# A change to a kernel

A Trainium2 kernel in raw Bass. Each change is traced through the code before it is run; then its result is given, and at the end why.

## The inputs

From the reference program:

~~~python
kernel_name = 'mk_sandwich_d2_jaxref_r8_24cd88'
~~~

The reference program's inputs, by name, type and shape:

~~~text
L0_attn_x: float32 [4, 512, 256]
L0_attn_w_qkv: float32 [6144, 256]
L0_attn_w_o: float32 [256, 2048]
L0_ffn_ln_w: float32 [256]
L0_ffn_ff_ln_w: float32 [256]
L0_ffn_wq: float32 [256, 2048]
L0_ffn_wk: float32 [256, 512]
L0_ffn_wv: float32 [256, 512]
L0_ffn_wo: float32 [2048, 256]
L0_ffn_wg: float32 [256, 16]
L0_ffn_w1: float32 [16, 256, 256]
L0_ffn_w3: float32 [16, 256, 256]
L0_ffn_w2: float32 [16, 256, 256]
L1_attn_ln_q_g: float32 [256]
L1_attn_ln_q_b: float32 [256]
L1_attn_Wq: float32 [256, 256]
L1_attn_bq: float32 [256]
L1_attn_ln_kv_g: float32 [256]
L1_attn_ln_kv_b: float32 [256]
L1_attn_Wkv: float32 [256, 512]
L1_attn_bkv: float32 [512]
L1_attn_ln_h_g: float32 [16]
L1_attn_ln_h_b: float32 [16]
L1_attn_Wo: float32 [256, 256]
L1_attn_bo: float32 [256]
L1_ffn_gate_w: float32 [16, 256]
L1_ffn_w_gate_up: float32 [16, 256, 352]
L1_ffn_w_down: float32 [16, 176, 256]
L1_ffn_shared_gate_up: float32 [256, 704]
L1_ffn_shared_down: float32 [352, 256]
~~~

## The kernel

This version passes the check below. Parts that the changes do not touch are left out, as marked.

~~~python
import numpy as np
from contextlib import ExitStack
import concourse.bass as bass
from concourse import mybir
F32 = mybir.dt.float32
F32R = mybir.dt.float32r
ALU = mybir.AluOpType
ACT = mybir.ActivationFunctionType
AX = mybir.AxisListType
ds = bass.ds
IOA = bass.IndirectOffsetOnAxis
I32 = mybir.dt.int32
U32 = mybir.dt.uint32
P = 128
BATCH, SEQ, DIM = 4, 512, 256
TOKENS = BATCH * SEQ
TILES = TOKENS // P
TB = SEQ // P
KD = DIM // P
# ... lines 20 to 22 left out
A_SCALE = float(1.0 / np.sqrt(A_HD))
NEG = -1e30
EXPERTS, SHARED, TOP_K = 16, 2, 4
M0_HIDDEN, M1_HIDDEN = 256, 176
class Chain:
    def __init__(self, eng, sem):
        self.eng, self.sem, self.n, self.base = eng, sem, 0, 0
# ... lines 30 to 33 left out
    def wait(self, mark=None):
        self.eng.wait_ge(self.sem, self.n + self.base if mark is None else mark)
class Core:
# ... lines 37 to 39 left out
    def sb(self, name, shape, dt=F32):
        return self.ctx.enter_context(self.nc.sbuf_tensor(name, shape, dt))
    def sem(self, name):
        self.sems.append(self.nc.alloc_semaphore(name=name))
        return self.sems[-1]
# ... lines 45 to 48 left out
def attention0(nc, c, w_dram, wo_dram):
    PAIRS = A_HEADS // 2
    U = 2 * BATCH
    with ExitStack() as st:
        def sb(name, shape, dt=F32):
            return st.enter_context(nc.sbuf_tensor(name, shape, dt))
        def pb(name, shape, dt=F32):
            return st.enter_context(nc.psum_tensor(name, shape, dt))
        sem = c.sem
# ... lines 58 to 91 left out
        s_d = sem("a_s_d")
# ... lines 93 to 95 left out
        with nc.Block() as block:
# ... lines 97 to 246 left out
            def _(dve):
# ... lines 248 to 267 left out
                def inverse(i, u):
# ... lines 269 to 271 left out
                    dve.reciprocal(rden[:, slot, :], den[:, slot, :]).then_inc(s_rd, 1)
# ... lines 273 to 317 left out
GROUPS = TILES // TB
def skewed(steps):
    for at in range(GROUPS + max(steps)):
        for level in sorted(steps):
# ... lines 322 to 328 stand in the diff
        def sem(n):
            return c.sem(f"{name}_{n}")
        rows = sb("rows", [P, GROUPS, TB, DIM]) if post else None
        scratch = sb("scratch", [P, 2, DIM])
        sty, stx, stn = sb("sty", [P, TILES, 6]), sb("stx", [P, TILES, 6]), sb("stn", [P, TILES, 6])
        mvy, mvx, mvn = sb("mvy", [P, TILES, 2]), sb("mvx", [P, TILES, 2]), sb("mvn", [P, TILES, 2])
        sdy, sdx, sdn = sb("sdy", [P, TILES]), sb("sdx", [P, TILES]), sb("sdn", [P, TILES])
        rsy, rsx, rsn = sb("rsy", [P, TILES]), sb("rsx", [P, TILES]), sb("rsn", [P, TILES])
        p_t = [st.enter_context(nc.psum_tensor(f"{name}_pt{i}", [P, SEQ], F32)) for i in range(4)]
        final = out_dram is not None
        has_y = residual and x_dram is None
        has_xn = residual and not final
        split = any(isinstance(o[0], tuple) for o in outs)
        def sems(used, *names):
            return [sem(n) if used else None for n in names]
        s_ld, = sems(x_dram is not None, "loaded")
        s_sum = [sem(f"sum_loaded{g}") for g in range(GROUPS)] if acc else None
        part = sb("part", [P, TILES, DIM]) if acc else None
        s_add, = sems(add is not None, "added")
        s_sty, s_mvy, s_sdy, s_rsy, s_yn, s_x = sems(has_y, "stat_y", "mean_y", "std_y", "rstd_y", "y_norm", "x_sum")
        s_stx, s_mvx, s_sdx, s_rsx, s_xn = sems(has_xn, "stat_x", "mean_x", "std_x", "rstd_x", "x_norm")
        s_scr, s_sdn, s_rsn, s_rows = sems(post is not None, "squares", "std_n", "rstd_n", "rows")
        s_sq, s_stn, s_mvn = sems(post == "ln", "norm_of_x", "stat_n", "mean_n")
        s_tr, s_ht = sems(not final, "transposed", "copied")
        s_hi, = sems(split, "high_part")
        s_out, = sems(final, "stored")
        def tiles(g):
            return range(g * TB, (g + 1) * TB)
        def src_rows(t):
            return rows[:, t // TB, t % TB, :] if post else c.XN[:, t, :]
        with nc.Block() as block:
            @block.sync
            def _(sp):
                if x_dram is not None:
                    for g in range(GROUPS):
                        sp.dma_start(c.X[:, g * TB:(g + 1) * TB, :],
                                     x_dram[g].rearrange("(t p) d -> p t d", p=P)).then_inc(s_ld, 16)
                        sp.wait_ge(s_ld, 16 * (g + 1))
                def rows_of(dram, g):
                    return dram[g * SEQ:(g + 1) * SEQ, 0:DIM].rearrange("(t p) d -> p t d", p=P)
                if acc:
# ... lines 370 to 385 stand in the diff
                        sp.dma_start(out_dram[g].rearrange("(t p) d -> p t d", p=P),
                                     c.X[:, g * TB:(g + 1) * TB, :]).then_inc(s_out, 16)
                    sp.wait_ge(s_out, 16 * GROUPS)
            @block.vector
            def _(dve):
# ... lines 391 to 405 left out
                def inverse(sd, ready, rs, done):
                    def do(g):
                        dve.wait_ge(ready, g + 1)
                        dve.reciprocal(rs[:, g * TB:(g + 1) * TB], sd[:, g * TB:(g + 1) * TB]).then_inc(done, 1)
# ... lines 410 to 418 left out
                def copy_out(g):
# ... lines 420 to 438 left out
                    x.then_inc(s_ht, 1)
# ... lines 440 to 460 left out
                skewed(steps)
            @block.gpsimd
# ... lines 463 to 468 stand in the diff
                    if add == "acc":
                        pool.wait_ge(s_sum[g], 32)
                        pool.tensor_tensor(grp(c.Y, g), grp(c.Y, g), grp(part, g), ALU.add).then_inc(s_add, 1)
                    if add == "xn":
                        pool.tensor_tensor(grp(c.XN, g), grp(c.XN, g), grp(c.Y, g), ALU.add).then_inc(s_add, 1)
                if has_y:
                    for g in range(GROUPS):
                        pool.wait_ge(s_yn, g + 1)
                        pool.tensor_tensor(grp(c.X, g), grp(c.X, g), grp(c.Y, g), ALU.add).then_inc(s_x, 1)
            @block.scalar
            def _(act):
                def root(mv, ready, sd, done):
                    def do(g):
                        act.wait_ge(ready, g + 1)
                        a, b = g * TB, (g + 1) * TB
                        act.activation(sd[:, a:b], mv[:, a:b, 1], ACT.Sqrt, bias=c.eps[:, :]).then_inc(done, 1)
                    return do
                def squares(g):
                    if add == "xn" or residual:
                        act.wait_ge(s_add if add == "xn" else s_xn, g + 1)
                    for t in tiles(g):
                        if t >= 2:
                            act.wait_ge(s_scr, t - 1)
                        act.activation(scratch[:, t % 2, :], c.XN[:, t, :], ACT.Square,
                                       accum_out=mvn[:, t, 0:1] if post == "rms" else c.NORM2[:, t:t + 1]).then_inc(s_scr, 1)
                def rms(g):
                    act.wait_ge(s_scr, TB * (g + 1))
                    a, b = g * TB, (g + 1) * TB
                    act.activation(sdn[:, a:b], mvn[:, a:b, 0], ACT.Sqrt, bias=c.eps[:, :],
                                   scale=1.0 / DIM).then_inc(s_sdn, 1)
# ... lines 499 to 503 left out
                def norm(g):
                    act.wait_ge(s_scr, TB * (g + 1))
                    a, b = g * TB, (g + 1) * TB
                    act.activation(c.NORM[:, a:b], c.NORM2[:, a:b], ACT.Sqrt).then_inc(s_sq, 1)
# ... lines 508 to 522 left out
                if post == "rms":
                    steps[11], steps[12], steps[15] = squares, rms, rms_rows
                if post == "ln":
# ... lines 526 to 531 stand in the diff
                    for g in range(GROUPS):
                        pe.wait_ge(s_rows if post else s_xn, g + 1)
                        if g >= 2:
                            pe.wait_ge(s_ht, g - 1)
                        for k in range(KD):
                            for t in tiles(g):
# ... lines 538 to 543 stand in the diff
B_UNITS = B_PAIRS * B_REP
def attention1(nc, c, w_dram, wo_dram, cos_dram, sin_dram):
    ITEMS = 2 * TB
# ... lines 547 to 549 left out
    RING = 8
    VLAG = CLAG + 1
    TOTAL = B_UNITS * ITEMS
    LOADS = {}
# ... lines 554 to 564 left out
    with ExitStack() as st:
        def sb(name, shape, dt=F32):
            return st.enter_context(nc.sbuf_tensor("b_" + name, shape, dt))
        def pb(name):
            return st.enter_context(nc.psum_tensor("b_" + name, [P, SEQ], F32))
        def sem(name):
            return c.sem("b_" + name)
# ... lines 572 to 807 left out
TOP_K = 4
def moe_dense(nc, c, name, experts, hidden, routed, w13_dram, w2_dram, gate_dram, grouped):
    REST = hidden - P
    packed = REST <= 64
    UP = 64
    WG = 3 * P - (16 if packed else 0) if packed else 4 * P
    PAIRS = experts // 2
    U = 2 * BATCH
    with ExitStack() as st:
        def sb(n, shape, dt=F32):
            return st.enter_context(nc.sbuf_tensor(f"{name}_{n}", shape, dt))
        def pb(n):
            return st.enter_context(nc.psum_tensor(f"{name}_{n}", [P, SEQ], F32))
        def sem(n):
            return c.sem(f"{name}_{n}")
# ... lines 823 to 825 left out
        sg = sb("sg", [P, 2, SEQ])
# ... lines 827 to 829 left out
        gw = sb("gw", [P, KD, routed])
        gw_hi, gw_lo = sb("gw_hi", [P, KD, routed], F32R), sb("gw_lo", [P, KD, routed], F32R)
        lg = sb("lg", [P, TILES, routed])
        ex = sb("ex", [P, TILES, routed])
        wt = sb("wt", [P, TILES, experts])
# ... lines 835 to 837 left out
        top, tsum, tinv = sb("top", [P, TILES]), sb("tsum", [P, TILES]), sb("tinv", [P, TILES])
# ... lines 839 to 844 left out
        s_gw, s_gw1, s_lg, s_lgc = sem("gate_w"), sem("gate_split"), sem("logits"), sem("logits_copied")
        s_dl, s_ex, s_rt = sem("shifted"), sem("exps"), sem("route")
        s_d = sem("dve")
# ... lines 848 to 868 left out
        with nc.Block() as block:
# ... lines 870 to 895 left out
                def logits():
                    pe.wait_ge(s_gw1, 2)
                    for t in range(TILES):
                        if t >= 4:
                            pe.wait_ge(s_lgc, t - 3)
                        rep = DIM // routed
                        parts = [[g[:, k, :].rearrange("p (o n) -> p o n", o=1).to_broadcast([P, rep, routed])
                                  for g in (gw_hi, gw_lo)] for k in range(KD)]
                        hts = [[h[:, k, t * P:(t + 1) * P] for h in (c.HT_hi, c.HT_lo)] for k in range(KD)]
                        out = p_y[t % 4][:, 0:DIM].rearrange("p (o n) -> p o n", o=rep)
                        product(pe, out, list(zip(hts, parts))).then_inc(s_lg, 1)
# ... lines 907 to 1001 left out
            def _(dve):
                chain = Chain(dve, s_d)
                def link(ins):
                    chain.add(ins)
                    chain.wait()
# ... lines 1007 to 1025 left out
                def column(x):
                    return x[:, :].rearrange("p (t o) -> p t o", o=1)
# ... lines 1028 to 1066 left out
                def add_y(i, u):
                    n = i * U + u
                    slot, b = u // BATCH, u % BATCH
                    if b == 0:
                        dve.wait_ge(s_ya, n)
                        e = i * 2 + slot
                        dve.tensor_copy(column_of(slot), wt[:, :, ds(e, 1)]).then_inc(s_we, 1)
# ... lines 1074 to 1087 left out
                def before():
# ... lines 1089 to 1092 left out
                    dve.memset(c.Y[:, :, :], 0.0).then_inc(s_z, 1)
# ... lines 1094 to 1100 left out
NB = (TOKENS * TOP_K + EXPERTS * (P - 1)) // P
NBC = NB + 1
ROWS = TOKENS + P
RCOLS = DIM + EXPERTS
# ... lines 1105 to 1112 stand in the diff
    with ExitStack() as st:
        def sb(n, shape, dt=F32):
            return st.enter_context(nc.sbuf_tensor(f"{name}_{n}", shape, dt))
# ... lines 1116 to 1130 stand in the diff
        CHUNKS = 4
        CHUNK = LISTS // CHUNKS
        l_a, l_b = sb("l_a", [P, 2 * CHUNK, P], F32R), sb("l_b", [P, 2 * CHUNK, NBC], F32R)
        pads, slots = sb("pads", [P, NBC]), sb("slots", [P, NBC], U32)
# ... lines 1135 to 1161 stand in the diff
        s_y, s_ye = sem("down"), sem("y_copied")
        iota = cst[:, 0:P]
        def block_numbers():
            return cst[:, 0:NBC].rearrange("p (o b) -> p o b", o=1).to_broadcast([P, CHUNK, NBC])
        def block_of(i):
            return blk[:, i * CHUNK:(i + 1) * CHUNK].rearrange("p (n o) -> p n o", o=1).to_broadcast([P, CHUNK, NBC])
# ... lines 1168 to 1188 stand in the diff
                    for i, lhs in enumerate((ones, tri)):
                        for r in range(TOP_K):
                            x = pe.matmul(p_cnt[i][:, 0:DIM].rearrange("p (e t) -> p e t", e=EXPERTS), lhs[:, :],
                                          hot[:, :, r, :].rearrange("p t e -> p e t"), start=(r == 0), stop=(r == TOP_K - 1))
                        x.then_inc(s_cnt, 1)
                def lists():
                    for i in range(CHUNKS):
                        pe.wait_ge(s_la, i + 1)
                        pe.wait_ge(s_lb, i + 1)
                        for n in range(i * CHUNK, (i + 1) * CHUNK):
                            at = n % (2 * CHUNK)
# ... lines 1200 to 1210 stand in the diff
                def gate_up(b):
                    if b % 4 == 0 and b < EXPERTS:
                        pe.wait_ge(s_wm[b // 4], 16)
# ... lines 1214 to 1216 left out
                    at = weights_at(b)
# ... lines 1218 to 1222 left out
                def turn_a(b):
# ... lines 1224 to 1227 left out
                    pe.transpose(p_a[b % 2][0:REST, P:2 * P], a[:, b % 2, P:hidden], c.ident[:, :]).then_inc(s_ta, 1)
                def down(b, at):
                    pe.wait_ge(s_at, b + 1)
                    if b >= 2:
                        pe.wait_ge(s_ye, b - 1)
                    for m, rows in enumerate((P, REST)):
# ... lines 1234 to 1240 stand in the diff
                turn_x(0)
                turn_x(1)
                at = {0: gate_up(0)}
                for b in range(NB + 1):
# ... lines 1245 to 1248 left out
                    if b < NB:
                        turn_a(b)
                    if b >= 1:
# ... lines 1252 to 1266 stand in the diff
                    if b >= 2:
                        act.wait_ge(s_h, b - 1)
                    if gain is None:
                        x = act.activation(x_t[:, b % 2, :, :].rearrange("p k n -> p (k n)"), p_x[b % 2][:, 0:DIM], ACT.Copy)
                    else:
                        for k in range(KD):
                            x = act.activation(x_t[:, b % 2, k, :], p_x[b % 2][:, k * P:(k + 1) * P], ACT.Copy,
                                               scale=gain[:, k:k + 1])
                    x.then_inc(s_xt, 1)
                def silu(b):
# ... lines 1277 to 1279 left out
                    act.activation(sg[:, b % 2, :], p_h[b % 2][:, 0:hidden], ACT.Silu).then_inc(s_sg, 1)
                def copy_y(b):
                    act.wait_ge(s_y, b + 1)
                    if b >= 4:
                        act.wait_ge(s_acc[b % 2], 16 * (b // 2 - 1))
                    act.activation(ys[:, b % 4, :], p_y[b % 2][:, 0:DIM], ACT.Copy).then_inc(s_ye, 1)
                act.wait_ge(s_cst, 16)
# ... lines 1287 to 1294 stand in the diff
                for b in range(NB + 1):
                    if b + 2 < NB:
                        copy_x(b + 2)
                    if b + 1 < NB:
                        silu(b + 1)
                    if b >= 1:
                        copy_y(b - 1)
# ... lines 1302 to 1328 stand in the diff
            def _(dve):
                chain = Chain(dve, s_d)
                def link(ins):
                    chain.add(ins)
                    chain.wait()
# ... lines 1334 to 1343 stand in the diff
                    shape = [P, TILES, 4, 4]
                    link(dve.tensor_reduce(gmax[:, :, :], grp, AX.X, ALU.max))
                    gt, eq = (cmp[:, i * TILES * 16:(i + 1) * TILES * 16].rearrange("p (t i j) -> p t i j", t=TILES, i=4)
# ... lines 1347 to 1355 left out
                    link(dve.tensor_scalar(grank[:, :, :], grank[:, :, :], 2.0, None, ALU.is_lt))
                    kept = grank[:, :, :].rearrange("p t (g o) -> p t g o", o=1).to_broadcast([P, TILES, 4, n])
                    link(dve.tensor_tensor(grp, grp, kept, ALU.mult))
# ... lines 1359 to 1365 stand in the diff
                    link(dve.tensor_copy(idxf[:, :, :], idx8[:, :, 0:TOP_K]))
                    full = [P, LISTS, EXPERTS]
                    dve.wait_ge(s_cst, 16)
                    numbers = cst[:, 0:EXPERTS].rearrange("p (o e) -> p o e", o=1).to_broadcast(full)
                    chosen = idxf[:, :, :].rearrange("p t (r o) -> p (t r) o", o=1).to_broadcast(full)
                    dve.tensor_tensor(hot[:, :, :, :].rearrange("p t r e -> p (t r) e"), numbers, chosen,
# ... lines 1372 to 1389 stand in the diff
                    link(dve.tensor_tensor_scan(incl[:, :, :].rearrange("p e t -> p (e t)"), seg, p_cnt[0][:, 0:DIM], 0.0,
                                                ALU.mult, ALU.add))
                    more = cmp[:, 0:EXPERTS * 15].rearrange("p (e j) -> p e j", e=EXPERTS)
                    shape = [P, EXPERTS, 15]
                    link(dve.tensor_tensor(more, incl[:, :, TILES - 1:TILES].to_broadcast(shape),
                                           cst[:, M_THR:M_THR + 15].rearrange("p (o j) -> p o j", o=1).to_broadcast(shape), ALU.is_gt))
# ... lines 1396 to 1419 stand in the diff
                    shape = [P, CHUNK, P]
                    dve.tensor_tensor(l_a[:, (i % 2) * CHUNK:(i % 2 + 1) * CHUNK, :],
                                      iota.rearrange("p (o n) -> p o n", o=1).to_broadcast(shape),
# ... lines 1423 to 1431 stand in the diff
                    dve.scalar_tensor_tensor(slots[:, :], p_ix[:, 0:NBC], -1.0, pads[:, :], ALU.add, ALU.add).then_inc(s_slot, 1)
                def block_tables():
                    shape = [P, NBC, EXPERTS]
# ... lines 1435 to 1437 left out
                    link(dve.tensor_reduce(ebp[:, :], view, AX.X, ALU.add))
                    dve.tensor_scalar(w_off[:, :], ebp[:, :], float(WC), float(-WC), ALU.mult, ALU.add).then_inc(s_tab, 1)
# ... lines 1440 to 1447 stand in the diff
                    dve.wait_ge(s_g, b + 1)
                    if b >= 2:
                        dve.wait_ge(s_ta, b - 1)
                    dve.scalar_tensor_tensor(a[:, b % 2, :], sg[:, b % 2, :], gcol[:, b % 4:b % 4 + 1],
                                             p_h[b % 2][:, hidden:HC], ALU.mult, ALU.mult).then_inc(s_a, 1)
                def copy_a(b):
# ... lines 1454 to 1457 left out
                        x = dve.tensor_copy(a_t[:, b % 2, :, :].rearrange("p m n -> p (m n)"), p_a[b % 2][:, 0:2 * P])
                    else:
                        dve.tensor_copy(a_t[:, b % 2, 0, :], p_a[b % 2][:, 0:P])
                        x = dve.tensor_copy(a_t[0:REST, b % 2, 1, :], p_a[b % 2][0:REST, P:2 * P])
                    x.then_inc(s_at, 1)
                dve.memset(sg[:, 0, 0:P], 1.0).then_inc(s_d, 1)
                chain.n += 1
                chain.wait()
                dve.tensor_copy(ones[:, :], sg[:, 0, 0:P]).then_inc(s_one, 1)
                dve.wait_ge(c.s_kept, 16 * c.kept)
                logits_in()
# ... lines 1469 to 1478 stand in the diff
                gate_column(0)
                for b in range(NB):
                    if b + 1 < NB:
# ... lines 1482 to 1484 left out
C_HEADS, C_HD = 16, 16
C_SLOT = 64
C_PAIRS = C_HEADS // 2
def attention2(nc, c, wq_dram, wkv_dram, wo_dram, bias_dram, bo_dram, gain_dram, cos_dram, sin_dram):
# ... lines 1489 to 1500 left out
    with ExitStack() as st:
        def sb(name, shape, dt=F32):
            return st.enter_context(nc.sbuf_tensor("c_" + name, shape, dt))
        def sem(name):
            return c.sem("c_" + name)
        first = st.enter_context(nc.psum_tensor("c_first", [P, 4, SEQ], F32))
        bank = [first[:, i, :] for i in range(4)]
        bank += [st.enter_context(nc.psum_tensor(f"c_bank{i}", [P, SEQ], F32)) for i in range(4, 8)]
        wq, wkv, wo = sb("wq", [P, KD, DIM]), sb("wkv", [P, KD, W2]), sb("wo", [P, KD, DIM])
        bias, bo = sb("bias", [P, 3 * DIM]), sb("bo", [P, DIM])
        gain = sb("gain", [P, 2, C_HD])
# ... lines 1512 to 1529 left out
        s_w, s_z, s_g, s_h = sem("weights"), sem("zeros"), sem("gains"), sem("h_copied")
        s_p, s_z0, s_scaled = sem("times_gain"), sem("first_zeros"), sem("scaled")
        s_tab, s_proj, s_qk, s_ab, s_r, s_sum = (sem(n) for n in ("tables", "proj", "qk", "products", "rotated", "sum"))
        s_cen, s_sq, s_ssq, s_std, s_rs = (sem(n) for n in ("centred", "square", "square_sum", "std", "rstd"))
# ... lines 1534 to 1537 left out
        s_s2, s_ex, s_pv, s_oe = sem("scores_t"), sem("exp"), sem("pv"), sem("o_copied")
# ... lines 1539 to 1672 left out
                    def square(t):
                        n = b * TB + t
                        act.wait_ge(s_cen, n + 1)
                        act.wait_ge(s_ssq, n)
                        act.activation(sq[:, :], qk[:, t, :], ACT.Square).then_inc(s_sq, 1)
# ... lines 1678 to 1882 left out
def sandwich(nc, x, a_w, a_wo, b_w, b_wo, b_cos, b_sin, m0_w, m0_gate, c_wq, c_wkv, c_wo, c_bias, c_bo, c_gain,
             c_cos, c_sin, m1_w13, m1_w2, m1_gate, ident, a_cos, a_sin, a_mask, b_mask, b_rows, before, scales, m_const, zeros,
             out):
    with ExitStack() as st:
        c = Core(nc, st)
        rows0 = nc.dram_tensor("rows0", (ROWS, RCOLS), F32).ap()
        acc0 = [nc.dram_tensor(f"acc0_{i}", (ROWS, DIM), F32).ap() for i in range(2)]
        c.s_zero, c.zeroed = nc.alloc_semaphore(name="scratch_zeroed"), 3
        c.X, c.XN, c.Y = (c.sb(n, [P, TILES, DIM]) for n in ("X", "XN", "Y"))
        c.ident, c.eps = c.sb("ident", [P, P]), c.sb("eps", [P, 1])
        c.NORM, c.NORM2 = c.sb("norm", [P, TILES]), c.sb("norm_squared", [P, TILES])
        c.scales = c.sb("scales", [P, 6, KD])
        ln_w, ff_ln_w, q_g, q_b, kv_g, kv_b = (c.scales[:, i, :] for i in range(6))
# ... lines 1896 to 1909 left out
        with ExitStack() as raw:
            c.HT = raw.enter_context(nc.sbuf_tensor("HT", [P, KD, TOKENS], F32))
# ... lines 1912 to 1928 left out
        with ExitStack() as split:
            c.HT = split.enter_context(nc.sbuf_tensor("HT0", [P, KD, TOKENS], F32))
            wc = KD * 2 * M0_HIDDEN + 2 * DIM
            c.WM = split.enter_context(nc.sbuf_tensor("WM0", [P, EXPERTS * wc], F32))
# ... lines 1933 to 1945 stand in the diff
            norm_stage(nc, c, "n3", add="acc", acc=acc0, post="ln", outs=((c.HTq, q_g, q_b), (c.HTkv, kv_g, kv_b)))
            attention2(nc, c, c_wq, c_wkv, c_wo, c_bias, c_bo, c_gain, c_cos, c_sin)
            c.free_semaphores()
        with ExitStack() as split:
            c.HT_hi, c.HT_lo = (split.enter_context(nc.sbuf_tensor(n, [P, KD, TOKENS], F32R)) for n in ("HT1_hi", "HT1_lo"))
            norm_stage(nc, c, "n4", outs=(((c.HT_hi, c.HT_lo), None, None),))
            c.before = split.enter_context(nc.sbuf_tensor("before1", [P, EXPERTS, EXPERTS], F32))
# ... lines 1953 to 1960 left out
def tables():
    f = np.float32
    pos = np.arange(SEQ, dtype=f)
# ... lines 1964 to 1982 left out
    m_const = np.zeros((P, M_COLS), f)
# ... lines 1984 to 1990 left out
    before = (expert[None, :] < expert[:, None]).astype(f)[None]
# ... lines 1992 to 2022 left out
    gate = np.concatenate([gu[:, :, :n], np.stack([sgu[:, :n], sgu[:, n:2 * n]])])
# ... lines 2024 to 2051 left out
~~~

## The check

Each version is built for the chip and then run in the instruction-level simulator with its race detector on. The run must end, and the outputs must be finite and agree with the reference within bounds. A version can fail by a data race, a semaphore race, a deadlock, NaN or inf, wrong values, a read of memory that it has not written, or a refusal by the build. The simulator fills memory that was never written with NaN and refuses most reads of bytes that still belong to an earlier tile.

## Change 1, to the kernel above

~~~diff
--- before.py
+++ after.py
@@ -322,7 +322,7 @@
             if 0 <= at - level < GROUPS:
                 steps[level](at - level)
 def norm_stage(nc, c, name, x_dram=None, add=None, residual=True, post=None, outs=(), out_dram=None,
-               fetch=None, store=None, keep=None, acc=None):
+               fetch=None, store=None, keep=None, acc=None, gate=None):
     with ExitStack() as st:
         def sb(n, shape, dt=F32):
             return st.enter_context(nc.sbuf_tensor(f"{name}_{n}", shape, dt))
@@ -370,16 +370,16 @@
                     for g in range(GROUPS):
                         for dst, src in zip((c.Y, part), acc):
                             sp.dma_start(dst[:, g * TB:(g + 1) * TB, :], rows_of(src, g)).then_inc(s_sum[g], 16)
+                if gate is not None:
+                    sp.dma_start(c.gw[:, :, :], gate).then_inc(c.s_gw, 16)
                 if keep is not None:
                     for g in range(GROUPS):
                         sp.dma_start(rows_of(keep, g), c.XN[:, g * TB:(g + 1) * TB, :]).then_inc(c.s_kept, 16)
                 if store is not None:
                     for g in range(GROUPS):
-                        fetch(sp, g)
                         sp.wait_ge(s_rows if post else s_xn, g + 1)
                         src = rows[:, g, :, :] if post else c.XN[:, g * TB:(g + 1) * TB, :]
                         sp.dma_start(rows_of(store, g), src).then_inc(c.s_stored, 16)
-                    sp.wait_ge(c.s_stored, 16 * GROUPS)
                 if final:
                     for g in range(GROUPS):
                         sp.wait_ge(s_x, g + 1)
@@ -463,6 +463,9 @@
             def _(pool):
                 def grp(b, g):
                     return b[:, g * TB:(g + 1) * TB, :]
+                if fetch is not None:
+                    for g in range(GROUPS):
+                        fetch(pool, g)
                 for g in range(GROUPS):
                     if add == "y":
                         pool.tensor_tensor(grp(c.Y, g), grp(c.Y, g), grp(c.XN, g), ALU.add).then_inc(s_add, 1)
@@ -526,6 +529,15 @@
                     steps[11], steps[12] = squares, norm
                     steps[13] = root(mvn, s_mvn, sdn, s_sdn)
                 skewed(steps)
+            def logits(pe, g):
+                if g == 0:
+                    pe.wait_ge(c.s_gw, 16)
+                pe.wait_ge(s_ht, g + 1)
+                for t in tiles(g):
+                    for k in range(KD):
+                        x = pe.matmul(c.p_lg[:, t * EXPERTS:(t + 1) * EXPERTS], c.HT[:, k, t * P:(t + 1) * P], c.gw[:, k, :],
+                                      start=(k == 0), stop=(k == 1))
+                x.then_inc(c.s_lg, 1)
             if not final:
                 @block.tensor
                 def _(pe):
@@ -538,6 +550,10 @@
                                 x = pe.transpose(p_t[2 * (g % 2) + k][:, (t % TB) * P:(t % TB + 1) * P],
                                                  src_rows(t)[:, k * P:(k + 1) * P], c.ident[:, :])
                         x.then_inc(s_tr, 1)
+                        if gate is not None and g >= 1:
+                            logits(pe, g - 1)
+                    if gate is not None:
+                        logits(pe, GROUPS - 1)
 B_HEADS, B_KV, B_HD = 32, 8, 64
 B_PAIRS = B_KV // 2
 B_REP = B_HEADS // B_KV
@@ -1105,8 +1121,7 @@
 LISTS = TILES * TOP_K
 M_TRI, M_SEG, M_THR, M_TOK, M_DUMP = P, 2 * P, 4 * P, 4 * P + 16, 5 * P - 96
 M_COLS = M_DUMP + 1
-def moe(nc, c, name, hidden, shared, gate_dram, const_dram, before_dram, rows_dram, acc_dram, w_of, s_wm, shared_dram, gain,
-        grouped):
+def moe(nc, c, name, hidden, const_dram, rows_dram, acc_dram, s_wm, gain, grouped):
     HC = 2 * hidden
     WC = KD * HC + 2 * DIM
     REST = hidden - P
@@ -1116,15 +1131,15 @@
         def sem(n):
             return c.sem(f"{name}_{n}")
         wm = c.WM
-        gw = sb("gw", [P, KD, EXPERTS])
         cst = sb("cst", [P, M_COLS])
+        RING = 8
         tri, ones = sb("tri", [P, P], F32R), sb("ones", [P, P], F32R)
         lg, ex, wt = sb("lg", [P, TILES, EXPERTS]), sb("ex", [P, TILES, EXPERTS]), sb("wt", [P, TILES, EXPERTS])
         top8, idx8 = sb("top8", [P, TILES, 8]), sb("idx8", [P, TILES, 8], U32)
         idxf = sb("idxf", [P, TILES, TOP_K])
         hot = sb("hot", [P, TILES, TOP_K, EXPERTS], F32R)
         tsum, tinv = sb("tsum", [P, TILES]), sb("tinv", [P, TILES])
-        incl, pos = sb("incl", [P, EXPERTS, TILES]), sb("pos", [P, EXPERTS, TILES])
+        incl, pos = sb("incl", [P, EXPERTS, TILES]), sb("pos", [P, TILES, EXPERTS])
         nbx, inb, base, base_p = (sb(n, [P, EXPERTS]) for n in ("nbx", "inb", "base", "base_p"))
         posr, blk, off = (sb(n, [P, LISTS]) for n in ("posr", "blk", "off"))
         posi, blki, offi = (sb(n, [P, LISTS], I32) for n in ("posi", "blki", "offi"))
@@ -1135,27 +1150,33 @@
         ebp, w_off = sb("ebp", [P, NBC]), sb("w_off", [P, NBC], I32)
         gmax, grank = sb("gmax", [P, TILES, 4]), sb("grank", [P, TILES, 4])
         plain = c.Y[:, :, :].rearrange("p t d -> p (t d)")
+        two = plain[:, 12 * DIM:14 * DIM].rearrange("p (t r e) -> p t r e", t=TILES, r=2)
+        l_d = plain[:, 0:2 * CHUNK * NBC].rearrange("p (s n b) -> p s n b", s=2, n=CHUNK)
         x_t = plain[:, 0:2 * DIM].rearrange("p (s k n) -> p s k n", s=2, k=KD)
         sg, a = (plain[:, i * DIM:i * DIM + 2 * hidden].rearrange("p (s n) -> p s n", s=2) for i in (2, 4))
         a_t = plain[:, 6 * DIM:8 * DIM].rearrange("p (s m n) -> p s m n", s=2, m=2)
         ys = plain[:, 8 * DIM:12 * DIM].rearrange("p (s n) -> p s n", s=4)
+        less = sb("less", [P, TILES])
+        s_less = sem("less")
         gsel, gcol = sb("gsel", [P, 4, EXPERTS]), sb("gcol", [P, 4])
         spare = c.XN[:, :, :].rearrange("p t d -> p (t d)")
-        cmp = spare[:, 0:NBC * EXPERTS]
+        cmp = spare[:, TILES * DIM - NBC * EXPERTS:TILES * DIM]
         l_r = spare[:, 0:2 * CHUNK * NBC].rearrange("p (s n b) -> p s n b", s=2, n=CHUNK)
-        hot_b = spare[:, NBC * EXPERTS:2 * NBC * EXPERTS].rearrange("p (b e) -> p b e", b=NBC)
-        xg = spare[:, 2 * NBC * EXPERTS:2 * NBC * EXPERTS + 4 * RCOLS].rearrange("p (s n) -> p s n", s=4)
-        bank = [st.enter_context(nc.psum_tensor(f"{name}_p{i}", [P, SEQ], F32)) for i in range(8)]
+        hot_b = spare[:, 0:NBC * EXPERTS].rearrange("p (b e) -> p b e", b=NBC)
+        xg = spare[:, NBC * EXPERTS:NBC * EXPERTS + RING * RCOLS].rearrange("p (s n) -> p s n", s=RING)
+        EARLY = (TILES * DIM - 2 * NBC * EXPERTS) // RCOLS
+        bank = [c.p_lg] + [st.enter_context(nc.psum_tensor(f"{name}_p{i}", [P, SEQ], F32)) for i in range(1, 8)]
         p_x, p_h, p_a, p_y = bank[0:2], bank[2:4], bank[4:6], bank[6:8]
-        p_lg, p_cnt, p_ix = bank[0:2], bank[2:4], bank[4]
-        s_cst, s_gw, s_gain = sem("constants"), sem("gate_w"), sem("gates_stored")
-        s_one, s_lg = sem("ones"), sem("logits")
+        p_cnt, p_ix = bank[2:4], bank[4]
+        s_cst, s_gain, s_one, s_top = sem("constants"), sem("gates_stored"), sem("ones"), sem("largest")
+        s_sum = sem("gate_sums")
         s_dl, s_ex, s_wt = sem("shifted"), sem("exps"), sem("gates")
         s_hot, s_cnt = sem("one_hot"), sem("counts")
-        s_la, s_lr, s_lb = (sem(n) for n in ("list_a", "list_raw", "list_b"))
+        s_pos, s_la, s_lr, s_ld, s_lb = (sem(n) for n in ("positions", "list_a", "list_raw", "list_distance", "list_b"))
+        s_sq = sem("list_square")
         s_ix, s_slot, s_tab = sem("slot_part"), sem("slots"), sem("tables")
         s_d = sem("dve")
-        s_xg = [sem(f"gathered{i}") for i in range(4)]
+        s_xg = [sem(f"gathered{i}") for i in range(RING)]
         s_acc = [sem(f"summed{i}") for i in range(2)]
         s_tx, s_xt, s_h, s_sg = sem("x_transposed"), sem("x_copied"), sem("gate_up"), sem("silu")
         s_g, s_a, s_ta, s_at = sem("gate_column"), sem("act_product"), sem("a_transposed"), sem("a_copied")
@@ -1168,21 +1189,12 @@
         with nc.Block() as block:
             @block.sync
             def _(sp):
-                sp.dma_start(gw[:, :, :], gate_dram).then_inc(s_gw, 16)
                 sp.dma_start(cst[:, :], const_dram).then_inc(s_cst, 16)
-                sp.wait_ge(s_wt, 1)
+                sp.wait_ge(s_wt, 3)
                 sp.dma_start(rows_dram[0:TOKENS, DIM:RCOLS].rearrange("(t p) e -> p t e", p=P), wt[:, :, :]).then_inc(s_gain, 16)
                 sp.wait_ge(s_gain, 16)
             @block.tensor
             def _(pe):
-                def logits():
-                    pe.wait_ge(s_gw, 16)
-                    for t in range(TILES):
-                        for k in range(KD):
-                            x = pe.matmul(p_lg[t // 8][:, (t % 8) * EXPERTS:(t % 8 + 1) * EXPERTS],
-                                          c.HT[:, k, t * P:(t + 1) * P], gw[:, k, :], start=(k == 0), stop=(k == 1))
-                        if t % 8 == 7:
-                            x.then_inc(s_lg, 1)
                 def counts():
                     pe.wait_ge(s_one, 2)
                     pe.wait_ge(s_hot, 1)
@@ -1200,11 +1212,11 @@
                             x = pe.matmul(p_ix[:, 0:NBC], l_a[:, at, :], l_b[:, at, :], start=(n == 0), stop=(n == LISTS - 1))
                         x.then_inc(s_ix, 1)
                 def turn_x(b):
-                    pe.wait_ge(s_xg[b % 4], 16 * (b // 4 + 1))
+                    pe.wait_ge(s_xg[b % RING], 16 * (b // RING + 1))
                     if b >= 2:
                         pe.wait_ge(s_xt, b - 1)
                     for k in range(KD):
-                        x = pe.transpose(p_x[b % 2][:, k * P:(k + 1) * P], xg[:, b % 4, k * P:(k + 1) * P], c.ident[:, :])
+                        x = pe.transpose(p_x[b % 2][:, k * P:(k + 1) * P], xg[:, b % RING, k * P:(k + 1) * P], c.ident[:, :])
                     x.then_inc(s_tx, 1)
                 def weights_at(b):
                     return pe.value_load(w_off[0:1, b:b + 1], min_val=0, max_val=(EXPERTS - 1) * WC)
@@ -1234,7 +1246,6 @@
                         x = pe.matmul(p_y[b % 2][:, 0:DIM], a_t[0:rows, b % 2, m, :],
                                       wm[0:rows, ds(at + (KD * HC + m * DIM), DIM)], start=(m == 0), stop=(m == 1))
                     x.then_inc(s_y, 1)
-                logits()
                 counts()
                 lists()
                 pe.wait_ge(s_tab, 1)
@@ -1252,15 +1263,26 @@
                         down(b - 1, at.pop(b - 1))
             @block.scalar
             def _(act):
+                def tokens_of(i, q):
+                    t = i * (CHUNK // TOP_K) + q
+                    return cst[:, M_TOK + t:M_TOK + t + 1]
+                def part_b(i, q):
+                    at = (i % 2) * CHUNK + q * TOP_K
+                    return l_b[:, at:at + TOP_K, :]
                 def list_b(i):
                     act.wait_ge(s_lr, i + 1)
-                    if i >= 2:
-                        act.wait_ge(s_ix, i - 1)
                     for q in range(CHUNK // TOP_K):
-                        t = i * (CHUNK // TOP_K) + q
-                        at = (i % 2) * CHUNK + q * TOP_K
-                        x = act.activation(l_b[:, at:at + TOP_K, :], l_r[:, i % 2, q * TOP_K:(q + 1) * TOP_K, :], ACT.Copy,
-                                           scale=cst[:, M_TOK + t:M_TOK + t + 1])
+                        x = act.activation(part_b(i, q), l_r[:, i, q * TOP_K:(q + 1) * TOP_K, :], ACT.Copy, scale=tokens_of(i, q))
+                    x.then_inc(s_lb, 1)
+                def square(i):
+                    act.wait_ge(s_ld, i + 1)
+                    act.activation(l_d[:, i, :, :], l_d[:, i, :, :], ACT.Square).then_inc(s_sq, 1)
+                def list_b_of_square(i):
+                    act.wait_ge(s_sq, i + 1)
+                    act.wait_ge(s_ix, i + 1)
+                    for q in range(CHUNK // TOP_K):
+                        x = act.activation(part_b(CHUNKS // 2 + i, q), l_d[:, i, q * TOP_K:(q + 1) * TOP_K, :], ACT.Relu,
+                                           bias=tokens_of(CHUNKS // 2 + i, q), scale=less[:, 4 * (2 + i) + q:4 * (2 + i) + q + 1])
                     x.then_inc(s_lb, 1)
                 def copy_x(b):
                     act.wait_ge(s_tx, b + 1)
@@ -1287,8 +1309,14 @@
                 act.activation(tri[:, :], cst[:, M_TRI:M_TRI + P], ACT.Copy).then_inc(s_one, 1)
                 act.wait_ge(s_dl, 1)
                 act.activation(ex[:, :, :], ex[:, :, :], ACT.Exp).then_inc(s_ex, 1)
-                for i in range(CHUNKS):
-                    list_b(i)
+                act.activation(less[:, :], cst[:, M_TOK:M_TOK + TILES], ACT.Copy, scale=-1.0).then_inc(s_less, 1)
+                act.wait_ge(s_less, 1)
+                list_b(0)
+                square(0)
+                list_b(1)
+                square(1)
+                list_b_of_square(0)
+                list_b_of_square(1)
                 copy_x(0)
                 copy_x(1)
                 silu(0)
@@ -1302,27 +1330,43 @@
             @block.gpsimd
             def _(pool):
                 def gather(b):
-                    if b >= 4:
-                        pool.wait_ge(s_tx, b - 3)
-                        pool.wait_ge(s_g, b - 3)
-                    pool.indirect_dma_start(out=xg[:, b % 4, :], out_offset=None, in_=rows_dram[:, :],
-                                            in_offset=IOA(ap=slots[:, b:b + 1], axis=0)).then_inc(s_xg[b % 4], 16)
+                    pool.indirect_dma_start(out=xg[:, b % RING, :], out_offset=None, in_=rows_dram[:, :],
+                                            in_offset=IOA(ap=slots[:, b:b + 1], axis=0)).then_inc(s_xg[b % RING], 16)
                 def add_rows(b):
                     pool.wait_ge(s_ye, b + 1)
                     if b >= 2:
                         pool.wait_ge(s_acc[b % 2], 16 * (b // 2))
                     pool.indirect_dma_start(out=acc_dram[b % 2][:, :], out_offset=IOA(ap=slots[:, b:b + 1], axis=0),
                                             in_=ys[:, b % 4, :], in_offset=None, compute_op=ALU.add).then_inc(s_acc[b % 2], 16)
+                full = [P, TILES, EXPERTS]
+                pool.wait_ge(s_top, 1)
+                pool.tensor_tensor(ex[:, :, :], lg[:, :, :], top8[:, :, 0:1].to_broadcast(full), ALU.subtract).then_inc(s_dl, 1)
+                pool.wait_ge(s_hot, 1)
+                pool.tensor_tensor(two, hot[:, :, 0:2, :].bitcast(F32), hot[:, :, 2:4, :].bitcast(F32), ALU.add).then_inc(s_wt, 1)
+                pool.wait_ge(s_wt, 1)
+                pool.tensor_tensor(wt[:, :, :], two[:, :, 0, :], two[:, :, 1, :], ALU.add).then_inc(s_wt, 1)
+                pool.wait_ge(s_wt, 2)
+                pool.wait_ge(s_ex, 1)
+                pool.tensor_tensor(wt[:, :, :], wt[:, :, :], ex[:, :, :], ALU.mult).then_inc(s_ex, 1)
+                pool.wait_ge(s_sum, 1)
+                pool.tensor_tensor(wt[:, :, :], wt[:, :, :], tinv[:, :].rearrange("p (t o) -> p t o", o=1).to_broadcast(full),
+                                   ALU.mult).then_inc(s_wt, 1)
+                pool.wait_ge(s_pos, 1)
+                for i in range(CHUNKS // 2):
+                    pool.tensor_tensor(l_d[:, i, :, :], block_numbers(), block_of(CHUNKS // 2 + i), ALU.subtract).then_inc(s_ld, 1)
                 pool.wait_ge(c.s_zero, 16 * c.zeroed)
                 pool.wait_ge(c.s_stored, 16 * c.stored)
                 pool.wait_ge(s_gain, 16)
                 pool.wait_ge(s_slot, 1)
-                for b in range(4):
+                for b in range(EARLY):
+                    gather(b)
+                pool.wait_ge(s_tab, 1)
+                for b in range(EARLY, RING):
                     gather(b)
                 for b in range(NB):
-                    if b + 4 < NB:
-                        gather(b + 4)
                     add_rows(b)
+                    if b + RING < NB:
+                        gather(b + RING)
                 for i in range(2):
                     pool.wait_ge(s_acc[i], 16 * ((NB + 1 - i) // 2))
             @block.vector
@@ -1334,10 +1378,8 @@
                 def four(x, shape):
                     return x.to_broadcast(shape)
                 def logits_in():
-                    for h in range(2):
-                        dve.wait_ge(s_lg, h + 1)
-                        x = dve.tensor_copy(lg[:, 8 * h:8 * (h + 1), :].rearrange("p t e -> p (t e)"), p_lg[h][:, 0:8 * EXPERTS])
-                    link(x)
+                    dve.wait_ge(c.s_lg, GROUPS)
+                    link(dve.tensor_copy(lg[:, :, :].rearrange("p t e -> p (t e)"), c.p_lg[:, 0:TILES * EXPERTS]))
                 def keep_groups():
                     n = EXPERTS // 4
                     grp = lg[:, :, :].rearrange("p t (g n) -> p t g n", g=4)
@@ -1359,7 +1401,8 @@
                 def choose():
                     for t in range(TILES):
                         x = dve.max(top8[:, t, :], lg[:, t, :])
-                    link(x)
+                    x.then_inc(s_top, 1)
+                    dve.wait_ge(s_top, 1)
                     for t in range(TILES):
                         x = dve.max_index(idx8[:, t, :], top8[:, t, :], lg[:, t, :])
                     link(x)
@@ -1372,18 +1415,12 @@
                                       ALU.is_equal).then_inc(s_hot, 1)
                 def column(x):
                     return x.rearrange("p (t o) -> p t o", o=1)
-                def gates():
-                    full = [P, TILES, EXPERTS]
-                    dve.wait_ge(s_hot, 1)
-                    dve.tensor_tensor(ex[:, :, :], lg[:, :, :], top8[:, :, 0:1].to_broadcast(full), ALU.subtract).then_inc(s_dl, 1)
-                    link(dve.tensor_reduce(wt[:, :, :], hot[:, :, :, :].bitcast(F32).rearrange("p t r e -> p t e r"), AX.X, ALU.add))
-                    dve.wait_ge(s_ex, 1)
-                    link(dve.tensor_tensor(wt[:, :, :], wt[:, :, :], ex[:, :, :], ALU.mult))
+                def gate_sums():
+                    dve.wait_ge(s_ex, 2)
                     link(dve.tensor_reduce(tsum[:, :], ex[:, :, :] if grouped else wt[:, :, :], AX.X, ALU.add))
-                    link(dve.reciprocal(tinv[:, :], tsum[:, :]))
                     if grouped:
-                        link(dve.tensor_scalar(tinv[:, :], tinv[:, :], 16.0, None, ALU.mult))
-                    dve.tensor_tensor(wt[:, :, :], wt[:, :, :], column(tinv[:, :]).to_broadcast(full), ALU.mult).then_inc(s_wt, 1)
+                        link(dve.tensor_scalar(tsum[:, :], tsum[:, :], 1.0 / 16.0, None, ALU.mult))
+                    dve.reciprocal(tinv[:, :], tsum[:, :]).then_inc(s_sum, 1)
                 def positions():
                     seg = cst[:, M_SEG:M_SEG + DIM]
                     dve.wait_ge(s_cnt, 1)
@@ -1396,24 +1433,26 @@
                     link(dve.tensor_reduce(nbx[:, :], more, AX.X, ALU.add))
                     link(dve.tensor_tensor_scan(inb[:, :], cst[:, M_SEG + 1:M_SEG + 2].to_broadcast([P, EXPERTS]), nbx[:, :], 0.0,
                                                 ALU.mult, ALU.add))
+                    gate_sums()
                     link(dve.tensor_tensor(base[:, :], inb[:, :], nbx[:, :], ALU.subtract))
                     link(dve.tensor_tensor(base[:, :], base[:, :], cst[:, 0:EXPERTS], ALU.add))
                     dve.tensor_scalar(base_p[:, :], base[:, :], float(P), None, ALU.mult)
                     dve.wait_ge(s_cnt, 2)
-                    link(dve.tensor_tensor(pos[:, :, :].rearrange("p e t -> p (e t)"), incl[:, :, :].rearrange("p e t -> p (e t)"),
+                    link(dve.tensor_tensor(incl[:, :, :].rearrange("p e t -> p (e t)"), incl[:, :, :].rearrange("p e t -> p (e t)"),
                                            p_cnt[1][:, 0:DIM], ALU.add))
-                    link(dve.tensor_tensor(pos[:, :, :], pos[:, :, :],
-                                           base_p[:, :].rearrange("p (e o) -> p e o", o=1).to_broadcast([P, EXPERTS, TILES]), ALU.add))
+                    link(dve.tensor_tensor(pos[:, :, :], incl[:, :, :].rearrange("p e t -> p t e"),
+                                           base_p[:, :].rearrange("p (o e) -> p o e", o=1).to_broadcast([P, TILES, EXPERTS]), ALU.add))
                     picked = cmp[:, 0:LISTS * EXPERTS].rearrange("p (t r e) -> p t r e", t=TILES, r=TOP_K)
                     link(dve.tensor_tensor(picked, hot[:, :, :, :].bitcast(F32),
-                                           pos[:, :, :].rearrange("p e (t o) -> p t o e", o=1).to_broadcast([P, TILES, TOP_K, EXPERTS]),
+                                           pos[:, :, :].rearrange("p t (o e) -> p t o e", o=1).to_broadcast([P, TILES, TOP_K, EXPERTS]),
                                            ALU.mult))
                     link(dve.tensor_reduce(posr[:, :], picked.rearrange("p t r e -> p (t r) e"), AX.X, ALU.add))
                     link(dve.tensor_copy(posi[:, :], posr[:, :]))
                     dve.tensor_scalar(blki[:, :], posi[:, :], 7, None, ALU.logical_shift_right)
                     link(dve.tensor_scalar(offi[:, :], posi[:, :], P - 1, None, ALU.bitwise_and))
-                    dve.tensor_copy(blk[:, :], blki[:, :])
+                    dve.tensor_copy(blk[:, :], blki[:, :]).then_inc(s_pos, 1)
                     link(dve.tensor_copy(off[:, :], offi[:, :]))
+                    dve.wait_ge(s_pos, 1)
                 def list_a(i):
                     if i >= 2:
                         dve.wait_ge(s_ix, i - 1)
@@ -1423,9 +1462,7 @@
                                       off[:, i * CHUNK:(i + 1) * CHUNK].rearrange("p (n o) -> p n o", o=1).to_broadcast(shape),
                                       ALU.is_equal).then_inc(s_la, 1)
                 def list_r(i):
-                    if i >= 2:
-                        dve.wait_ge(s_lb, i - 1)
-                    dve.tensor_tensor(l_r[:, i % 2, :, :], block_numbers(), block_of(i), ALU.is_equal).then_inc(s_lr, 1)
+                    dve.tensor_tensor(l_r[:, i, :, :], block_numbers(), block_of(i), ALU.is_equal).then_inc(s_lr, 1)
                 def slot_lists():
                     dve.wait_ge(s_ix, CHUNKS)
                     link(dve.tensor_scalar(pads[:, :], p_ix[:, 0:NBC], 0.0, cst[:, M_DUMP:M_DUMP + 1], ALU.is_equal, ALU.mult))
@@ -1440,8 +1477,8 @@
                     link(dve.tensor_tensor(hot_b, cst[:, 1:1 + EXPERTS].rearrange("p (o e) -> p o e", o=1).to_broadcast(shape),
                                            ebp[:, :].rearrange("p (b o) -> p b o", o=1).to_broadcast(shape), ALU.is_equal))
                 def gate_column(b):
-                    dve.wait_ge(s_xg[b % 4], 16 * (b // 4 + 1))
-                    link(dve.tensor_tensor(gsel[:, b % 4, :], xg[:, b % 4, DIM:RCOLS], hot_b[:, b, :], ALU.mult))
+                    dve.wait_ge(s_xg[b % RING], 16 * (b // RING + 1))
+                    link(dve.tensor_tensor(gsel[:, b % 4, :], xg[:, b % RING, DIM:RCOLS], hot_b[:, b, :], ALU.mult))
                     dve.tensor_reduce(gcol[:, b % 4:b % 4 + 1], gsel[:, b % 4, :], AX.X, ALU.add).then_inc(s_g, 1)
                 def product(b):
                     dve.wait_ge(s_sg, b + 1)
@@ -1469,10 +1506,10 @@
                 if grouped:
                     keep_groups()
                 choose()
-                gates()
                 positions()
                 for i in range(CHUNKS):
-                    list_r(i)
+                    if i < CHUNKS // 2:
+                        list_r(i)
                     list_a(i)
                 slot_lists()
                 block_tables()
@@ -1933,13 +1970,16 @@
             s_wm = [c.sem(f"m0_weights{i}") for i in range(GROUPS)]
             c.s_kept, c.s_stored = c.sem("m0_kept"), c.sem("m0_stored")
             c.kept = c.stored = GROUPS
-            def fetch(sp, g):
+            c.gw = split.enter_context(nc.sbuf_tensor("gate0", [P, KD, EXPERTS], F32))
+            c.p_lg = split.enter_context(nc.psum_tensor("logits0", [P, SEQ], F32))
+            c.s_lg, c.s_gw = c.sem("m0_logits"), c.sem("m0_gate_w")
+            def fetch(pool, g):
                 n = EXPERTS // GROUPS
-                sp.dma_start(c.WM[:, g * n * wc:(g + 1) * n * wc].rearrange("p (e n) -> p e n", e=n),
+                pool.dma_start(c.WM[:, g * n * wc:(g + 1) * n * wc].rearrange("p (e n) -> p e n", e=n),
                              m0_w[g * n:(g + 1) * n].rearrange("e p n -> p e n")).then_inc(s_wm[g], 16)
             norm_stage(nc, c, "n2", residual=False, post="rms", outs=((c.HT, ff_ln_w, None),), fetch=fetch, store=rows0,
-                       keep=acc0[0])
-            moe(nc, c, "m0", M0_HIDDEN, 0, m0_gate, m_const, before, rows0, acc0, None, s_wm, None, ff_ln_w, False)
+                       keep=acc0[0], gate=m0_gate)
+            moe(nc, c, "m0", M0_HIDDEN, m_const, rows0, acc0, s_wm, ff_ln_w, False)
             c.free_semaphores()
         with ExitStack() as two:
             c.HTq, c.HTkv = (two.enter_context(nc.sbuf_tensor(n, [P, KD, TOKENS], F32)) for n in ("HTq", "HTkv"))
~~~

### Trace

1. The hunks in order.
 - `norm_stage` gains `gate`. SP loads `c.gw` (`c.s_gw`), no longer calls `fetch`, and loses `sp.wait_ge(c.s_stored, 16 * GROUPS)`.
 - Pool now issues `fetch` (WM0, `s_wm`).
 - PE runs `logits` inside the norm stage into `c.p_lg` (`s_ht`, `c.s_lg`).
 - `moe` parameters shrink; `RING` is 8; `pos` is transposed; new views `two` and `l_d` in Y; new `less`; `cmp`, `hot_b`, `xg` move in XN; bank 0 becomes `c.p_lg`; new semaphores.
 - `moe` SP waits `s_wt` 3; PE loses its logits and uses `% RING`.
 - ACT builds list parts 2 and 3 from squares.
 - Pool takes gate arithmetic, `l_d` and the gather order.
 - DVE: `logits_in`, `s_top`, `gate_sums`, `positions`, `list_r`, `gate_column`.
 - `sandwich` allocates `c.gw`, `c.p_lg` and two semaphores, and changes the calls.

2. Gate load and logits. `c.gw` is written by one DMA, and `pe.wait_ge(c.s_gw, 16)` precedes the first use. At g=1, PE transposes group 1, then `logits(pe, 0)` waits `s_ht` 1, which follows `s_tr` 1, already sent. After the loop `logits(pe, 3)` waits `s_ht` 4. `copy_out` increments once per group in its printed line, which fits `pe.wait_ge(s_ht, g - 1)`. No cycle appears.

3. Does `start` at each tile lose sums in the shared bank? Columns are `t*16..t*16+16`, 256 in all, within one bank. The `start` matmul clears the bank's bits but not its data, as the Trainium skill's PSUM page states, and the k=1 matmul of the same tile follows at once, adding onto its own columns. Finished tiles are not added to again. `c.s_lg` reaches 4 and `dve.wait_ge(c.s_lg, GROUPS)` closes the read. Banks: 1+4 in the norm stage, 1+7 in `moe`.

4. Fetch on Pool. WM0 outlives both stages, PE still waits `s_wm[b // 4]`, and each semaphore has one DMA. Nothing else in this call gives Pool work (`add=None`, `residual=False`). Closed.

5. The removed wait. The call is `post="rms"`, so `rows = sb("rows", [P, GROUPS, TB, DIM])` exists, 4*4*256*4 = 16384 bytes per partition, and it is the first `sb` of the stage's own `ExitStack`. The store is `sp.dma_start(rows_of(store, g), src).then_inc(c.s_stored, 16)` with `src = rows[:, g, :, :]`. Question: who now waits for these reads before the bytes are reused? On leaving `norm_stage`, `rows` is deallocated while up to four stores may be in flight. The only remaining wait printed is Pool's `pool.wait_ge(c.s_stored, 16 * c.stored)`, deep in `moe`, after `s_wt`, `s_ld` and the rest.

6. What lands on those bytes? `moe` allocates in the same `split` scope, first `cst` (545*4 = 2180 bytes), then `tri` (512) and `ones` (512). If the freed range is reused from its start, `ones` lies at about 2692..3204, inside `rows[:, 0]` (0..4096). `lg`, `ex`, `wt`, `top8`, `hot` follow through groups 1 and 2. X, XN, Y, HT0 and WM0 take 5 large buffers, 48+16+96 = 160 KiB, and `l_a` alone is 16 KiB and `l_b` 10 KiB, so little room exists for `moe` to avoid the freed range.

7. Is any of these writes ordered after the store's read? SP issues the `cst` load right after the stores on the same queue. The Trainium skill's DMA page makes the completion semaphore the ordering that a kernel has; queue order is not a substitute. Even if a completed `cst` load implied finished earlier reads on that queue, DVE does not wait for it: it does `dve.memset(sg...)` in Y, then `dve.tensor_copy(ones[:, :], sg[:, 0, 0:P]).then_inc(s_one, 1)` with only its own chain wait in front. `dve.wait_ge(c.s_kept, ...)` comes later and counts the `keep` DMAs, which are other transfers. A barrier of engines at the end of a Block would show that SP issued the stores, not that they ended; the old explicit wait, and the ones on `s_out`, `s_gain` and `s_acc`, play that part elsewhere. So the store's SBUF read and DVE's write of `ones` have no order. By contrast `keep` reads `c.XN`, which is not freed, and DVE waits for it before `cmp` is written.

8. Gate arithmetic on Pool. `s_top` 1 covers `lg` and `top8`. `s_dl` leads to Exp, `s_ex` 1; Pool waits `s_ex` 1 before its own increment to 2, so no earlier increment confuses `gate_sums`, which waits 2. `s_wt` runs 1, 2, 3 on Pool and SP waits 3. `two` is 16*2*16 = 512 floats at 3072..3584 of Y, beyond `ys` (2048..3072). All operands are SBUF, legal for Pool. The final product waits `s_sum`, after DVE's read of `wt`.

9. Lists. `l_d` takes 0..2560 of Y, over `sg` at 512. The `ones` copy reads `sg` before `s_one` 2, which PE needs for `s_cnt`, which DVE needs before `s_pos`; Pool's `l_d` write follows. Values: relu(tok - tok*d²) gives tok at d=0 and 0 otherwise, provided tok is not negative. Part 2 waits `s_ix` 1 before overwriting the `l_b` half of chunk 0, part 3 waits `s_ix` 2. ACT order `list_b(0)`, `square(0)`, `list_b(1)` needs `s_lr` and `s_ld`, both sent without waiting on ACT's list parts. No cycle.

10. XN layout. NB = 10224//128 = 79, NBC = 80, so `hot_b` is 0..1280, `xg` 1280..3456, `cmp` 2816..4096. `EARLY` = 1536//272 = 5, ending at 2640, under 2816. The early gathers wait `s_slot`, after `s_ix` 4, so `l_r` (0..2560) is dead. The other three wait `s_tab`, after the last `cmp` read. Closed.

11. Ring reuse. `gather(b + 8)` has no waits of its own; it follows `add_rows(b)`, which waits `s_ye` b+1. That count follows `down(b)`, `product(b)` and `gate_column(b)`, and `gate_up(b)` through `turn_x(b)`. For b=0 slot 0 is free; for the last, b=70 loads block 78. `s_xg` of one slot has one DMA in flight.

12. `positions`: `incl` is overwritten after its linked read in `more`; `pos` is [P, 16, 16] under matching rearranges. Growth in space is small.

13. Forecast. Every arithmetic and semaphore rearrangement in `moe` closes. The one open fault is step 7: the row stores read the stage-local `rows` after its release, and the early `ones` and `cst` writes reuse those bytes with no wait on `c.s_stored`. It exists on every schedule as a missing order and is met at the start of `moe`. The race detector is expected to report it; the remaining doubt is the unseen allocator placement and what the end of a Block waits for.

Verdict before the run: it fails with a data race (chance of passing: 33 in 100).

### Result

The version read memory that it had not written, or went out of bounds.

~~~text
RuntimeError: Attempt to read data for sbuf tensor n2_rows (id: 80) accessed memory that's potentially conflicting with
  - m0_lg (line 1130, 
~~~

## Trying a fix

Step 7 found this fault. The tensor read, `n2_rows` (id 80), is `rows`; the conflicting `m0_lg` (line 1130, the rest is cut) is `lg` from step 6. A repair must finish the stores before a later tensor is written on the bytes of `rows`; here the removed wait returns to SP inside `norm_stage`.

~~~diff
--- before.py
+++ after.py
@@ -381,4 +381,5 @@
                         src = rows[:, g, :, :] if post else c.XN[:, g * TB:(g + 1) * TB, :]
                         sp.dma_start(rows_of(store, g), src).then_inc(c.s_stored, 16)
+                    sp.wait_ge(c.s_stored, 16 * GROUPS)
                 if final:
                     for g in range(GROUPS):
~~~

Four stores bring `c.s_stored` to 64, the count awaited, so SP leaves the block only after every read of `rows`. The wait needs no later work and adds no cycle or space. `fetch` stays on Pool and the logits stay on PE. `keep` reads `c.XN`, which survives the stage, and DVE waits `c.s_kept`. The remaining risk is a second fault in the rearranged `moe`, hidden by the early stop, though steps 8 to 12 found none. Chance of passing: 83 in 100.

The patched version passed the check.

The patched version passed, which confirms that waiting for the row stores inside `norm_stage` is enough in the simulator; it was not run on a chip. The patch cures the fault and gives up only the overlap of the last stores with `moe`. That the stores must finish before a later tensor is written on the bytes of `rows` is right, but the removed wait is not the only way to it: owning `rows` in `split` would move its release behind Pool's wait on `c.s_stored`, if it fits. The patch also relies on the other engines not passing the end of the Block before SP does; the code of the Block is not printed, and the passing run is in keeping with it. "Every read of `rows`" holds for the stores; PE reads it as well.

## Why change 1 failed

A DMA may read a tensor only while that tensor still owns its bytes; the message and the stated check give this rule. Before the change, `sp.wait_ge(c.s_stored, 16 * GROUPS)` kept SP in the block of `norm_stage` until the stores had ended.

A chip could be harmed too: nothing orders the store's read before DVE writes the reused bytes, and the Trainium skill's DMA page gives the completion semaphore as the ordering a kernel has.

The trace in hindsight. Steps 5 to 7 reached the real cause; step 13 misjudged how it would be met: "The race detector is expected to report it". The check's text already named, apart from a data race, a simulator that "refuses most reads of bytes that still belong to an earlier tile", and step 5 had itself written that "`rows` is deallocated while up to four stores may be in flight". A read through a released name is close to that kind.

Step 6 singled out `ones` and only mentioned `lg` as following. If placement restarts at the freed base without padding, its own sizes put `lg` at 3204 to 4228, across the 4096-byte border into group 1. The other sums hold on recount: 160 KiB of large buffers, `EARLY` = 5, the gathers ending at 2640 below `cmp` at 2816. The trace claimed no second fault, and the patched version showed none.

To carry over. When a change removes a completion wait at the end of a stage, check whether a DMA may still read or write a tensor that the stage's scope frees, and whether a later tensor takes those bytes with no other wait for that DMA. For a read, expect that the simulator may refuse it by ownership of the bytes, as it did here, and not only report a race.
